# A change to a kernel

A Trainium2 kernel in raw Bass. Each change is traced through the code before it is run; then its result is given, and at the end why.

## The inputs

From the reference program:

~~~python
kernel_name = 'mk_adaln_attn_ffn_d1_seqx_r8_3a2bba'
~~~

The reference program's inputs, by name, type and shape:

~~~text
x: float32 [4, 256, 256]
fside_BxSxS_0: float32 [4, 256, 256]
cond_512: float32 [4, 64]
L0_cond_w: float32 [256]
L0_cond_u: float32 [256]
L0_attn_key: float32 [2, 256, 256]
L0_attn_value: float32 [2, 256, 256]
L0_attn_Wqkv: float32 [768, 256]
L0_attn_bqkv: float32 [768]
L0_attn_Wproj: float32 [256, 256]
L0_attn_bproj: float32 [256]
L0_cond2_w: float32 [256]
L0_cond2_u: float32 [256]
L0_ffn_gate_w: float32 [64, 256]
L0_ffn_gate_bias: float32 [64]
L0_ffn_w1: float32 [64, 64, 256]
L0_ffn_w2: float32 [64, 256, 64]
L0_ffn_shared_up: float32 [256, 256]
L0_ffn_shared_down: float32 [256, 256]
~~~

## The kernel

This version passes the check below. Parts that the changes do not touch are left out, as marked.

~~~python
from contextlib import ExitStack
import concourse.bass as bass
from concourse import mybir
P = 128
B, S, C = 4, 256, 256
TOK = B * S
KC = C // P
H, HD = 16, 16
HB = H // KC
QT = S // P
E, I = 64, 64
G, GT, TOPK = 8, 4, 6
EG = E // G
TILES = E * I // P
SHARED = 256 // P
NT = TILES + SHARED
UNITS = 2 * NT
HEAD = 18
TD = 64
ROLE = 4
STACK = ROLE * HD
MAXROW = 96
HT = 512
SCALE = float(HD) ** 0.5
SLOTS = 3
RING = 4
PRING = 8
BIG = 1.0e30
NONE = -3.0e38
F32 = mybir.dt.float32
F32R = mybir.dt.float32r
I32 = mybir.dt.int32
ALU = mybir.AluOpType
ACT = mybir.ActivationFunctionType
AX_X = mybir.AxisListType.X
V_W1, V_U1, V_W2, V_U2, V_BQ, V_BK, V_BP = (KC * n for n in range(7))
NVEC = 7 * KC
def bass_adaln_attn_ffn(nc, xT, fT, cond, vecs, w_in, w_out, gate_w, bv, gate_bias, tiles, out):
    gates = nc.dram_tensor("gates", (NT, 2, TOK), F32, kind="Internal").ap()
    with ExitStack() as ctx:
        def sb(name, shape, dt=F32):
            return ctx.enter_context(nc.sbuf_tensor(name, shape, dt))
        def sem(name):
            return ctx.enter_context(nc.semaphore(name))
        ps = ctx.enter_context(nc.psum_tensor("ps", [P, 8, 512], F32))
# ... lines 46 to 144 left out
        fwd_ready, bwd_ready, numden_ready, den_ready = sem("fwd_ready"), sem("bwd_ready"), sem("numden_ready"), sem("den_ready")
# ... lines 146 to 150 left out
        t_ready, prob_ready, pv_ready, o_raw_ready = sem("t_ready"), sem("prob_ready"), sem("pv_ready"), sem("o_raw_ready")
        rsum_ready, o_tok_ready, o_ch_ready, x1_ready = sem("rsum_ready"), sem("o_tok_ready"), sem("o_ch_ready"), sem("x1_ready")
        clip2_ready, ex2_ready, lne2_ready, lnsum2_ready, rec2_ready = sem("clip2_ready"), sem("ex2_ready"), sem("lne2_ready"), sem("lnsum2_ready"), sem("rec2_ready")
        hid2_ready, hid_hi_ready, hid_lo_ready = sem("hid2_ready"), sem("hid_hi_ready"), sem("hid_lo_ready")
        gex_ready, route, wful_ready, w_ch_ready = sem("gex_ready"), sem("route"), sem("wful_ready"), sem("w_ch_ready")
        t_hi_ready, t_lo_ready, h_ready, relu_ready = sem("t_hi_ready"), sem("t_lo_ready"), sem("h_ready"), sem("relu_ready")
        sq_ready, act_ready, act_hi_ready, act_lo_ready = sem("sq_ready"), sem("act_ready"), sem("act_hi_ready"), sem("act_lo_ready")
        down_done, res_ready = sem("down_done"), sem("res_ready")
        def slot(b, half):
            return (KC * b + half) % SLOTS
        def turn(b, half):
            return (KC * b + half) // SLOTS + 1
        def bank_s(n):
            return ps[:, n % 2, :].rearrange("p (t k) -> p t k", t=QT)
        def bank_t(n):
            return ps[:, 2 + n % 2, :].rearrange("p (t q) -> p t q", t=QT)
        def bank_o():
            return ps[:, 4, 0:S]
        jobs = [("q", 0), ("k", 0), ("v", 0)]
        for b in range(B):
            nxt, last = b + 1 < B, b > 0
            jobs += [("v", b)] if last else []
            jobs += [("q", b + 1)] if nxt else []
            jobs += [("m", b, 0)]
            jobs += [("ot", b - 1, 0), ("ot", b - 1, 1)] if last else []
            jobs += [("k", b + 1)] if nxt else []
            jobs += [("oc", b - 1), ("proj", b - 1)] if last else []
            jobs += [("m", b, 1)]
            jobs += [("gate", b - 1)] if last else []
            jobs += [("wt", b - 2)] if b > 1 else []
        jobs += [("ot", B - 1, 0), ("ot", B - 1, 1), ("oc", B - 1), ("proj", B - 1), ("wt", B - 2),
                 ("gate", B - 1), ("wt", B - 1)]
        job_no = {job: n for n, job in enumerate(jobs)}
        def job_bank(job):
            return ps[:, 6 + job_no[job] % 2, :]
        def job_begin(eng, job):
            n = job_no[job]
            if n >= 2:
                eng.wait_ge(misc_free[n % 2], n // 2)
        def job_sem(job):
            return misc_full[job_no[job] % 2]
        def job_wait(eng, job):
            n = job_no[job]
            eng.wait_ge(misc_full[n % 2], n // 2 + 1)
        def job_free(job):
            return misc_free[job_no[job] % 2]
        def bank_h(k):
            return ps[:, k, :]
        def bank_acc(oc, half):
            return ps[:, 2 + 2 * oc + half, :]
        def tok(b):
            return slice(b * S, (b + 1) * S)
        block = ctx.enter_context(nc.Block())
        @block.sync
        def _(sp):
            def load_f(b):
                sp.dma_start(f_sb[:, :, tok(b)], fT[:, :, tok(b)]).then_inc(ld_f[b], 16)
            def load_x(b):
                sp.dma_start(x_sb[:, :, tok(b)], xT[:, :, tok(b)]).then_inc(ld_x[b], 16)
            sp.dma_start(vec[:], vecs).then_inc(ld_vec, 16)
            sp.dma_start(cond_sb[:], cond.partition_broadcast(P)).then_inc(ld_vec, 16)
            load_f(0)
# ... lines 213 to 220 left out
            def load_raw(t, k):
                sp.dma_start(raw[:, k], tiles[t]).then_inc(ld_raw[k], 16)
            def load_spread(half, t, k):
                for r in range(2):
                    sp.dma_start(spread[r * (P // 2):(r + 1) * (P // 2), k],
                                 gates[t, r, half * HT:(half + 1) * HT].unsqueeze(0).broadcast_to([P // 2, HT])
                                 ).then_inc(ld_spread[k], 16)
            def store_gates(b):
                sp.wait_ge(w_ch_ready, b + 1)
                sp.dma_start(gates[SHARED:NT, :, tok(b)].rearrange("t r s -> (t r) s"), w_ch[:, tok(b)]).then_inc(st_gates, 16)
            def load_unit(n, half, t, k):
                sp.wait_ge(t_lo_ready, n - RING + 1)
                load_raw(t, k)
                sp.wait_ge(act_ready, n - RING + 1)
                load_spread(half, t, k)
            def load_stack(b, half):
                n = slot(b, half)
                if turn(b, half) > 1:
                    sp.wait_ge(t_ready, HB * (KC * b + half - SLOTS + 1))
                for w in range(2):
                    for m, (part, ready) in enumerate(((qk_hi, qk_hi_ready), (qk_lo, qk_lo_ready))):
                        sp.wait_ge(ready, 4 * b + 2 * w + half + 1)
                        for role in ((m, m + 2), (2 * m, 2 * m + 1))[w]:
                            sp.dma_start((q_st, k_st)[w][role * HD:(role + 1) * HD, n].bitcast(F32),
                                         part[:, w, half].bitcast(F32)).then_inc(ld_stack[n], 16)
            def load_rows(b, half):
                for n, (src, ready) in enumerate(((nmax_hi, nmax_hi_ready), (nmax_lo, nmax_lo_ready))):
                    sp.wait_ge(ready, KC * b + half + 1)
                    dst = q_st[MAXROW + n:MAXROW + n + 1, slot(b, half)]
                    sp.dma_start(dst.rearrange("p h (t q) -> p (h t) q", t=QT).bitcast(F32),
                                 src[:, half, :].bitcast(F32)).then_inc(ld_rows[slot(b, half)], 16)
# ... lines 252 to 255 left out
            sp.dma_start(wo[:], w_out).then_inc(ld_wo, 16)
            sp.dma_start(bvs[:], bv.rearrange("(c p) -> p c", p=P), allow_slow_non_contiguous=True).then_inc(ld_wo, 16)
            load_f(3)
            load_x(3)
            sp.dma_start(gw[:], gate_w).then_inc(ld_gate, 16)
            sp.dma_start(gbb[:], gate_bias.partition_broadcast(P)).then_inc(ld_gate, 16)
            sp.dma_start(gates[0:SHARED].rearrange("t r (c s) -> (t r c) s", s=S), ones[:]).then_inc(st_ones, 16)
            for b in range(B):
                load_rows(b, 0)
                if b + 1 < B:
                    load_stack(b + 1, 0)
                if b + 1 == B:
                    sp.wait_ge(ex_ready, 4 * B)
                    sp.wait_ge(esum_ready, 4 * B)
                    for n in range(RING):
                        load_raw(n, n)
                load_rows(b, 1)
                if b + 1 < B:
                    load_stack(b + 1, 1)
            sp.wait_ge(st_ones, 16)
            sp.wait_ge(lnsum1_ready, B)
            sp.wait_ge(bwd_ready, 8 * B)
            store_gates(0)
            store_gates(1)
            sp.wait_ge(st_gates, 32)
            for n in range(RING):
                load_spread(0, n, n)
            for n in range(RING, HEAD + RING):
                load_unit(n, 0, n, n % RING)
                if n == 8:
                    store_gates(2)
            store_gates(3)
            with sp.Fori(0, (NT - HEAD - RING) // RING) as i:
                for k in range(RING):
                    n = RING * i + HEAD + RING + k
                    load_unit(n, 0, n, (HEAD + k) % RING)
            sp.wait_ge(st_gates, 64)
            with sp.Fori(0, NT // RING) as i:
                for k in range(RING):
                    load_unit(RING * i + NT + k, 1, RING * i + k, (NT + k) % RING)
            for n in range(UNITS - NT % RING, UNITS):
                load_unit(n, 1, n - NT, n % RING)
            for half in range(2):
                for oc in range(KC):
                    sp.wait_ge(res_ready, 2 * half + oc + 1)
                    sp.dma_start(out[:, oc, half * HT:(half + 1) * HT], res[:, oc, half, :]).then_inc(st_out, 16)
            sp.wait_ge(st_out, 16 * 2 * KC)
        @block.gpsimd
        def _(pool):
# ... lines 305 to 309 left out
            def products(b):
                f = f_sb[:, :, tok(b)]
                pool.wait_ge(ld_f[b], 16)
                if b > 0:
                    pool.wait_ge(bwd_ready, 8 * b)
                pool.wait_ge(ex_ready, 4 * b + 1)
                g.tensor_tensor(ekv[:], ex[:, 0], f, ALU.mult).then_inc(pool_pre, 1)
                for n in range(2):
                    pool.wait_ge(ex_ready, 4 * b + (2, 4)[n])
                    g.tensor_tensor(gk[:, n], gk[:, n], ex[:, 0], ALU.subtract).then_inc(pool_pre, 1)
                    pool.wait_ge(pool_pre, 5 * b + 2 * n + 2)
                    g.tensor_tensor(gkv[:, n], gk[:, n], f, ALU.mult).then_inc(pool_pre, 1)
            def sums(b, n, which):
                pool.wait_ge(pool_pre, 5 * b + 2 * n + (3, 2)[which])
                pool.wait_ge(fwd_ready, 8 * b + 4 * n + (4, 2)[which])
                row = 2 * which + n
                g.tensor_tensor(scan[:, row], scan[:, row], (gkv, gk)[which][:, n], ALU.add).then_inc(esum_ready, 1)
            def add_logs1(b):
                pool.wait_ge(ln1_ready, 2 * (b + 1))
                g.tensor_tensor(den1[:], den1[:], ex[:, 3], ALU.add).then_inc(lnsum1_ready, 1)
            def add_logs2(b):
                pool.wait_ge(lne2_ready, 2 * (b + 1))
                g.tensor_tensor(den2[:, b % 3], den2[:, b % 3], ex2[:], ALU.add).then_inc(lnsum2_ready, 1)
            def split_hidden(b):
                pool.wait_ge(hid_hi_ready, b + 1)
                g.tensor_tensor(hid_lo[:, :, tok(b)], hid2[:], hid_hi[:, :, tok(b)].bitcast(F32),
                                ALU.subtract).then_inc(hid_lo_ready, 1)
# ... lines 337 to 358 left out
            def square(n, k):
                pool.wait_ge(relu_ready, n + 1)
                g.tensor_tensor(sq[:, k], relu[:, k], relu[:, k], ALU.mult).then_inc(sq_ready, 1)
# ... lines 362 to 368 left out
        def _(sc):
# ... lines 370 to 377 left out
            a.activation(tex[:], tsum[:], ACT.Exp, scale=-1.0).then_inc(setup_exp, 1)
            def exponentials(b, first, last):
                if b > 0 and first == 0:
                    sc.wait_ge(esum_ready, 4 * b)
                    sc.wait_ge(bwd_ready, 8 * b)
                    sc.wait_ge(lnsum1_ready, b)
                for i in range(first, last):
                    n = (0, 1, 3, 2)[i]
                    sc.wait_ge(clip_ready, 6 * b + (1, 3, 4, 6)[i])
                    a.activation(ex[:, n], clip[:, n], ACT.Exp, scale=1.0 if n < 3 else -1.0).then_inc(ex_ready, 1)
                if last == 4:
                    sc.wait_ge(ex_ready, 4 * b + 3)
                    a.activation(ex[:, 3], ex[:, 3], ACT.Ln, bias=1.0).then_inc(ln1_ready, 1)
            def log_den(b):
                sc.wait_ge(den_ready, 2 * b + 1)
                a.activation(den1[:], den1[:], ACT.Ln).then_inc(ln1_ready, 1)
            def reciprocal1(b):
                sc.wait_ge(lnsum1_ready, b + 1)
                a.activation(den1[:], den1[:], ACT.Exp, scale=-1.0).then_inc(rec1_ready, 1)
            def evacuate_qk(b, w):
                sc.wait_ge(ld_vec, 32)
                if b > 0:
                    for half in range(KC):
                        sc.wait_ge(ld_stack[slot(b - 1, half)], 128 * turn(b - 1, half))
                job = ("qk"[w], b)
                job_wait(sc, job)
                for t in range(KC):
                    u = (V_BQ, V_BK)[w] + t
                    a.activation(qk_hi[:, w, t], job_bank(job)[:, t * S:(t + 1) * S], ACT.Identity,
                                 bias=vec[:, u:u + 1]).then_inc(qk_hi_ready, 1)
            def negate_max(b, half):
                job = ("m", b, half)
                job_wait(sc, job)
                if b > 0:
                    sc.wait_ge(ld_rows[slot(b - 1, half)], 32 * turn(b - 1, half))
                a.activation(nmax_hi[:, half], job_bank(job)[0:H, 0:P], ACT.Copy, scale=-1.0).then_inc(nmax_hi_ready, 1)
            def probabilities(b, first, last):
                for h in range(first, last):
                    n = H * b + h
                    sc.wait_ge(t_ready, n + 1)
                    if n >= PRING:
                        sc.wait_ge(pv_ready, (n - PRING) // 4 + 1)
                    a.activation(prob[:, n % PRING], bank_t(n), ACT.Exp, scale=SCALE).then_inc(prob_ready, 1)
            def evacuate_o(b, grp):
                sc.wait_ge(pv_ready, 4 * b + grp + 1)
                if b > 0:
                    n = job_no[("ot", b - 1, 1)]
                    sc.wait_ge(misc_full[n % 2], n // 2 + 1)
                a.activation(o_raw[:, grp], bank_o(), ACT.Copy).then_inc(o_raw_ready, 1)
            def evacuate_o_ch(b):
                job_wait(sc, ("oc", b))
                if b > 0:
                    n = job_no[("proj", b - 1)]
                    sc.wait_ge(misc_full[n % 2], n // 2 + 1)
                a.activation(o_ch[:], job_bank(("oc", b)).rearrange("p (t q) -> p t q", t=KC), ACT.Copy).then_inc(o_ch_ready, 1)
                sc.wait_ge(o_ch_ready, b + 1)
                sc.sem_inc(job_free(("oc", b)), 1)
            def second_exp(b):
                sc.wait_ge(clip2_ready, b + 1)
                a.activation(ex2[:], ex2[:], ACT.Exp, scale=-1.0).then_inc(ex2_ready, 1)
                sc.wait_ge(den_ready, 2 * b + 2)
                a.activation(den2[:, b % 3], den2[:, b % 3], ACT.Ln).then_inc(lne2_ready, 1)
                sc.wait_ge(ex2_ready, b + 1)
                a.activation(ex2[:], ex2[:], ACT.Ln, bias=1.0).then_inc(lne2_ready, 1)
            def second_rec(b):
                sc.wait_ge(lnsum2_ready, b + 1)
                a.activation(den2[:, b % 3], den2[:, b % 3], ACT.Exp, scale=-1.0).then_inc(rec2_ready, 1)
            def round_hidden(b):
                sc.wait_ge(hid2_ready, b + 1)
                a.activation(hid_hi[:, :, tok(b)], hid2[:], ACT.Copy).then_inc(hid_hi_ready, 1)
            def gate_exp(b):
                job = ("gate", b)
                job_wait(sc, job)
                a.activation(gex[:], job_bank(job)[:, 0:QT * E].rearrange("p (t e) -> p t e", t=QT), ACT.Exp,
                             scale=-1.0).then_inc(gex_ready, 1)
                sc.wait_ge(gex_ready, b + 1)
                sc.sem_inc(job_free(job), 1)
            def evacuate_w(b):
                job_wait(sc, ("wt", b))
                a.activation(w_ch[:, tok(b)], job_bank(("wt", b))[0:E, 0:S], ACT.Copy).then_inc(w_ch_ready, 1)
                sc.wait_ge(w_ch_ready, b + 1)
                sc.sem_inc(job_free(("wt", b)), 1)
            def split_hi(n, k, turns):
                sc.wait_ge(ld_raw[k], 16 * turns)
                if not isinstance(n, int) or n >= RING:
                    sc.wait_ge(down_done, n - RING + 1)
                a.activation(t_hi[:, k], raw[:, k], ACT.Copy).then_inc(t_hi_ready, 1)
            def rectify(n, k):
                sc.wait_ge(h_ready, n + 1)
                if not isinstance(n, int) or n >= 2:
                    sc.wait_ge(sq_ready, n - 1)
                a.activation(relu[:, k], bank_h(k), ACT.Relu).then_inc(relu_ready, 1)
            def round_act(n, k):
                sc.wait_ge(act_ready, n + 1)
                if not isinstance(n, int) or n >= 2:
                    sc.wait_ge(down_done, n - 1)
                a.activation(act_hi[:, k], act[:, k], ACT.Copy).then_inc(act_hi_ready, 1)
            def evacuate_v(b):
                job = ("v", b)
                job_wait(sc, job)
                for t in range(QT):
                    if t == 0:
                        sc.wait_ge(dve_const, 1)
                        if b > 1:
                            sc.wait_ge(pv_ready, 4 * (b - 1))
                    src = job_bank(job)[:, t * C:(t + 1) * C].rearrange("p (h d) -> p h d", d=HD)
                    a.activation(v_aug[:, b % 2, t, :, 0:HD], src, ACT.Copy).then_inc(v_ready, 1)
                sc.wait_ge(v_ready, QT * (b + 1))
                sc.sem_inc(job_free(job), 1)
# ... lines 487 to 495 left out
            for b in range(B):
# ... lines 497 to 521 left out
                if b + 1 == B:
                    split_hi(0, 0, 1)
                    split_hi(1, 1, 1)
                if b > 0:
                    second_exp(b - 1)
                probabilities(b, 6, 7)
                if b > 0:
                    second_rec(b - 1)
                probabilities(b, 7, 8)
                if b + 2 < B:
                    log_den(b + 2)
                evacuate_o(b, 0)
                if b > 0:
                    round_hidden(b - 1)
                if b + 1 == B:
                    probabilities(b, HB, HB + 2)
                if b > 0:
                    gate_exp(b - 1)
                if b + 2 < B:
                    reciprocal1(b + 2)
                evacuate_o(b, 1)
                if b > 1:
                    evacuate_w(b - 2)
            probabilities(B - 1, HB + 2, HB + 4)
            probabilities(B - 1, HB + 4, H)
            evacuate_o(B - 1, 2)
            evacuate_o(B - 1, 3)
            for n in range(HEAD):
                rectify(n, n % 2)
                if n == 1:
                    evacuate_o_ch(B - 1)
                if n == 3:
                    second_exp(B - 1)
                if n == 4:
                    second_rec(B - 1)
                if n == 5:
                    round_hidden(B - 1)
                if n == 6:
                    gate_exp(B - 1)
                if n > 0:
                    round_act(n - 1, (n - 1) % 2)
                split_hi(n + 2, (n + 2) % RING, (n + 2) // RING + 1)
                if n == 3:
                    evacuate_w(B - 2)
                if n == 14:
                    evacuate_w(B - 1)
            with sc.Fori(0, (UNITS - 2 - HEAD) // RING) as i:
                for k in range(RING):
                    n = RING * i + HEAD + k
                    rectify(n, k % 2)
                    round_act(n - 1, (k + 1) % 2)
                    split_hi(n + 2, (HEAD + k + 2) % RING, i + (HEAD + k + 2) // RING + 1)
            for n in range(UNITS - 2, UNITS):
                rectify(n, n % 2)
                round_act(n - 1, (n - 1) % 2)
            round_act(UNITS - 1, 1)
        @block.vector
        def _(dve):
            v = nc.vector
            TT = v.tensor_tensor
# ... lines 582 to 586 left out
            def clips(b):
# ... lines 588 to 591 left out
                f = f_sb[:, :, tok(b)]
                v.tensor_scalar(clip[:, 0], f, 30.0, None, ALU.min).then_inc(clip_ready, 1)
                def raised(n, u):
                    for c in range(KC):
                        v.tensor_scalar(clip[:, 1 + n, c], f[:, c], vec[:, u + c:u + c + 1], 30.0,
                                        ALU.add, ALU.min).then_inc(clip_ready, 1)
                raised(0, V_U1)
                dve.wait_ge(ld_x[b], 16)
                v.tensor_scalar(clip[:, 3], x_sb[:, :, tok(b)], -41.0, None, ALU.max).then_inc(clip_ready, 1)
                raised(1, V_U2)
            dve.wait_ge(ld_vec, 32)
            v.tensor_reduce(tsum[:], cond_sb[:], AX_X, ALU.add).then_inc(tsum_ready, 1)
            dve.wait_ge(setup_exp, 4)
            v.tensor_scalar(tden[:], tex[:], 1.0, None, ALU.add).then_inc(setup_step, 1)
            dve.wait_ge(setup_step, 1)
            v.reciprocal(tf[:], tden[:]).then_inc(setup_step, 1)
# ... lines 608 to 611 left out
            for n in range(2 * KC):
                v.tensor_scalar(decay[:, n], thalf[:], dbase[:, n:n + 1], None, ALU.mult).then_inc(decay_ready, 1)
            clips(0)
            def scans(b, n, which, back):
# ... lines 616 to 624 left out
                for c in range(KC):
# ... lines 626 to 629 left out
                    v.tensor_tensor_scan(dst, decay[:, n * KC + c, b:b + 1].broadcast_to([P, S]), src, 0.0,
                                         ALU.mult, ALU.add).then_inc((fwd_ready, bwd_ready)[back], 1)
            def num_den(b, n, which):
                if n == 0 and b > 0:
# ... lines 634 to 637 left out
                dve.wait_ge(esum_ready, 4 * b + 2 * n + 2 - which)
                dve.wait_ge(bwd_ready, 8 * b + 4 * n + (4, 2)[which])
                row = 2 * which + n
                TT(dst, scan[:, row], scan[:, 4 + row], ALU.add).then_inc(numden_ready, 1)
                if which == 1:
                    dve.wait_ge(numden_ready, 4 * b + 2 * n + 1)
                    v.tensor_scalar(dst, dst, 1e-8, None, ALU.max).then_inc(den_ready, 1)
            def first_sums(which):
                dve.wait_ge(pool_pre, (3, 2)[which])
                dve.wait_ge(fwd_ready, (4, 2)[which])
                row = 2 * which
                TT(scan[:, row], scan[:, row], (gkv, gk)[which][:, 0], ALU.add).then_inc(esum_ready, 1)
            def first_logs():
                dve.wait_ge(ln1_ready, 2)
                TT(den1[:], den1[:], ex[:, 3], ALU.add).then_inc(lnsum1_ready, 1)
            def hidden1(b):
                dve.wait_ge(rec1_ready, b + 1)
                dve.wait_ge(numden_ready, 4 * b + 2)
                if b > 0:
                    job_wait(dve, ("v", b - 1))
                v.scalar_tensor_tensor(hid1[:], num1[:], cfac[:, b:b + 1], den1[:], ALU.mult,
                                       ALU.mult).then_inc(hid1_ready, 1)
            def split_qk(b, w):
                u = (V_BQ, V_BK)[w]
                job = ("qk"[w], b)
                dve.wait_ge(qk_hi_ready, 4 * b + 2 * w + 2)
                for t in range(KC):
                    v.scalar_tensor_tensor(qk_lo[:, w, t], job_bank(job)[:, t * S:(t + 1) * S],
                                           vec[:, u + t:u + t + 1], qk_hi[:, w, t].bitcast(F32), ALU.add,
                                           ALU.subtract).then_inc(qk_lo_ready, 1)
                dve.wait_ge(qk_lo_ready, 4 * b + 2 * w + 2)
                dve.sem_inc(job_free(job), 1)
            def maximum(b, h):
                n = H * b + h
                dve.wait_ge(s_ready, n + 1)
                if b > 1 and h == 0:
                    n2 = job_no[("m", b - 2, 1)]
                    dve.wait_ge(misc_full[n2 % 2], n2 // 2 + 1)
                v.tensor_reduce(mx[:, b % 2, h], bank_s(n), AX_X, ALU.max).then_inc(max_ready, 1)
            def low_max(b, half):
                job = ("m", b, half)
                dve.wait_ge(nmax_hi_ready, KC * b + half + 1)
                v.scalar_tensor_tensor(nmax_lo[:, half], job_bank(job)[0:H, 0:P], -1.0, nmax_hi[:, half].bitcast(F32),
                                       ALU.mult, ALU.subtract).then_inc(nmax_lo_ready, 1)
                dve.wait_ge(nmax_lo_ready, KC * b + half + 1)
                dve.sem_inc(job_free(job), 1)
            def normalise(b, first, last):
                for qt in range(first, last):
                    job = ("ot", b, qt)
                    job_wait(dve, job)
                    src = job_bank(job).rearrange("p (h c) -> p h c", c=32)
                    if b > 0 and qt == 0:
                        n = job_no[("oc", b - 1)]
                        dve.wait_ge(misc_full[n % 2], n // 2 + 1)
                    v.reciprocal(rsum[:, qt], src[:, :, HD]).then_inc(rsum_ready, 1)
                    dve.wait_ge(rsum_ready, QT * b + qt + 1)
                    TT(o_tok[:, qt], src[:, :, 0:HD], rsum[:, qt].unsqueeze(2).broadcast_to([P, H, HD]),
                       ALU.mult).then_inc(o_tok_ready, 1)
                    dve.wait_ge(o_tok_ready, QT * b + qt + 1)
                    dve.sem_inc(job_free(job), 1)
            def residual(b):
                job = ("proj", b)
                job_wait(dve, job)
                if b == 0:
                    dve.wait_ge(bias_sum, 1)
                for c in range(KC):
                    v.scalar_tensor_tensor(x1[:, c, tok(b)], job_bank(job)[:, c * S:(c + 1) * S],
                                           bias[:, c:c + 1], x_sb[:, c, tok(b)], ALU.add,
                                           ALU.add).then_inc(x1_ready, 1)
                dve.wait_ge(x1_ready, KC * (b + 1))
                dve.sem_inc(job_free(job), 1)
                if b > 0:
                    dve.wait_ge(lnsum2_ready, b)
                v.tensor_scalar(ex2[:], x1[:, :, tok(b)], -41.0, None, ALU.max).then_inc(clip2_ready, 1)
            def hidden2(b):
                dve.wait_ge(rec2_ready, b + 1)
                dve.wait_ge(numden_ready, 4 * b + 4)
                if b > 0:
                    dve.wait_ge(hid_hi_ready, b)
                    dve.wait_ge(hid_lo_ready, b)
                    n = job_no[("gate", b - 1)]
                    dve.wait_ge(misc_full[n % 2], n // 2 + 1)
                v.scalar_tensor_tensor(hid2[:], num2[:, b % 3], cfac[:, b:b + 1], den2[:, b % 3], ALU.mult,
                                       ALU.mult).then_inc(hid2_ready, 1)
            def router(b):
                count = [b * ROUTE_STEPS]
                def step(ins):
                    ins.then_inc(route, 1)
                    count[0] += 1
                def settled():
                    dve.wait_ge(route, count[0])
# ... lines 729 to 810 left out
            ROUTE_STEPS = 32
            def split_lo(n, k):
                dve.wait_ge(t_hi_ready, n + 1)
                TT(t_lo[:, k], raw[:, k], t_hi[:, k].bitcast(F32), ALU.subtract).then_inc(t_lo_ready, 1)
# ... lines 815 to 840 left out
            for b in range(B):
# ... lines 842 to 887 left out
                if b == 0:
                    dve.wait_ge(bias_ready, 1)
                    TT(bias[:], ps[:, 4, S:S + KC], vec[:, V_BP:V_BP + KC], ALU.add).then_inc(bias_sum, 1)
                low_max(b, 1)
                if b + 1 == B:
# ... lines 893 to 903 left out
                route_last = router(b - 1) if b > 0 else iter(())
            def gated(n, k, s, turns):
                dve.wait_ge(sq_ready, n + 1)
                dve.wait_ge(ld_spread[s], 32 * turns)
                if not isinstance(n, int) or n >= 2:
                    dve.wait_ge(act_hi_ready, n - 1)
                    dve.wait_ge(act_lo_ready, n - 1)
                TT(act[:, k], sq[:, k], spread[:, s], ALU.mult).then_inc(act_ready, 1)
            def low_act(n, k):
                dve.wait_ge(act_hi_ready, n + 1)
                TT(act_lo[:, k], act[:, k], act_hi[:, k].bitcast(F32), ALU.subtract).then_inc(act_lo_ready, 1)
            def result(half):
                dve.wait_ge(down_done, (half + 1) * NT)
                for oc in range(KC):
                    TT(res[:, oc, half], bank_acc(oc, half), x1[:, oc, half * HT:(half + 1) * HT],
                       ALU.add).then_inc(res_ready, 1)
            for _ in route_last:
                pass
            normalise(B - 1, 0, QT)
            route_last = router(B - 1)
            for n in range(HEAD):
                if n > 0:
                    low_act(n - 1, (n - 1) % 2)
                gated(n, n % 2, n % RING, n // RING + 1)
                split_lo(n + 2, (n + 2) % RING)
                if n == 1:
                    residual(B - 1)
                if n == 3:
                    dve.wait_ge(lne2_ready, 2 * B)
                    TT(den2[:, (B - 1) % 3], den2[:, (B - 1) % 3], ex2[:], ALU.add).then_inc(lnsum2_ready, 1)
                if n == 4:
                    hidden2(B - 1)
                if n == 5:
                    dve.wait_ge(hid_hi_ready, B)
                    TT(hid_lo[:, :, tok(B - 1)], hid2[:], hid_hi[:, :, tok(B - 1)].bitcast(F32),
                       ALU.subtract).then_inc(hid_lo_ready, 1)
                if n >= 6:
                    for _ in range(3):
                        next(route_last, None)
            assert next(route_last, None) is None
            def loop(first, units):
                with dve.Fori(0, units // RING) as i:
                    for k in range(RING):
                        n = RING * i + first + k
                        low_act(n - 1, (first + k + 1) % 2)
                        gated(n, (first + k) % 2, (first + k) % RING, i + (first + k) // RING + 1)
                        split_lo(n + 2, (first + k + 2) % RING)
            loop(HEAD, NT - HEAD)
            for n in range(NT, NT + RING):
                low_act(n - 1, (n - 1) % 2)
                gated(n, n % 2, n % RING, n // RING + 1)
                split_lo(n + 2, (n + 2) % RING)
            result(0)
# ... lines 957 to 963 left out
        def _(pe):
            mm = nc.tensor.matmul
            def project(b, name, first=0, last=KC):
                pe.wait_ge(hid1_ready, b + 1)
                job = (name, b)
# ... lines 969 to 980 left out
            def scores(b, h):
                n = H * b + h
                if h % HB == 0:
                    pe.wait_ge(ld_stack[slot(b, h // HB)], 128 * turn(b, h // HB))
                if n >= 2:
                    pe.wait_ge(max_ready, n - 1)
                for qt in range(QT):
                    last = mm(bank_s(n)[:, qt], q_st[0:MAXROW, slot(b, h // HB), h % HB, qt * P:(qt + 1) * P],
                              k_st[0:MAXROW, slot(b, h // HB), h % HB, :], start=True, stop=True)
                last.then_inc(s_ready, 1)
            def turn_max(b, half):
                job = ("m", b, half)
                job_begin(pe, job)
                pe.wait_ge(max_ready, H * b + HB * (half + 1))
                nc.tensor.transpose(job_bank(job)[0:H, 0:P],
                                    mx[:, b % 2, half * HB:(half + 1) * HB].rearrange("p h t -> p (h t)"),
                                    ident[:]).then_inc(job_sem(job), 1)
            def shifted_scores(b, h):
                n = H * b + h
                if h % HB == 0:
                    pe.wait_ge(ld_rows[slot(b, h // HB)], 32 * turn(b, h // HB))
                if n >= 2:
                    pe.wait_ge(prob_ready, n - 1)
                for kt in range(QT):
                    last = mm(bank_t(n)[:, kt], k_st[0:MAXROW + 2, slot(b, h // HB), h % HB, kt * P:(kt + 1) * P],
                              q_st[0:MAXROW + 2, slot(b, h // HB), h % HB, :], start=True, stop=True)
                last.then_inc(t_ready, 1)
            def keep_busy(b, grp, h):
                n = slot(b, h // HB)
                pe.wait_ge(o_raw_ready, 4 * b + grp)
                for kt in range(QT):
                    mm(ps[:, 4, 0:S], k_st[0:MAXROW, n, h % HB, kt * P:(kt + 1) * P], q_st[0:MAXROW, n, h % HB, :],
                       start=True, stop=True)
            def values(b, grp):
                if 4 * b + grp > 0:
                    pe.wait_ge(o_raw_ready, 4 * b + grp)
                else:
                    pe.wait_ge(bias_sum, 1)
                pe.wait_ge(v_ready, QT * (b + 1))
                pe.wait_ge(prob_ready, H * b + 4 * grp + 4)
                for kt in range(QT):
                    for j in range(4):
                        h = 4 * grp + j
                        last = mm(bank_o()[32 * j:32 * j + 32, :], v_aug[:, b % 2, kt, h, :],
                                  prob[:, (H * b + h) % PRING, kt, :], start=(kt == 0), stop=(kt == QT - 1))
                last.then_inc(pv_ready, 1)
            def turn_out(b, first=0, last=QT):
                pe.wait_ge(o_raw_ready, 4 * (b + 1))
                for qt in range(first, last):
                    job = ("ot", b, qt)
                    job_begin(pe, job)
                    for grp in range(4):
                        done = nc.tensor.transpose(job_bank(job)[:, grp * P:(grp + 1) * P],
                                                   o_raw[:, grp, qt * P:(qt + 1) * P], ident[:])
                    done.then_inc(job_sem(job), 1)
            def turn_normalised(b):
                job = ("oc", b)
                job_begin(pe, job)
                pe.wait_ge(o_tok_ready, QT * (b + 1))
                for c in range(KC):
                    for qt in range(QT):
                        last = nc.tensor.transpose(job_bank(job)[:, c * S + qt * P:c * S + (qt + 1) * P],
                                                   o_tok[:, qt, c * HB:(c + 1) * HB].rearrange("p h d -> p (h d)"), ident[:])
                last.then_inc(job_sem(job), 1)
            def project_out(b):
                job = ("proj", b)
                job_begin(pe, job)
                pe.wait_ge(o_ch_ready, b + 1)
                for t in range(KC):
                    for c in range(KC):
                        last = mm(job_bank(job)[:, t * S:(t + 1) * S], wo[:, c, t * P:(t + 1) * P], o_ch[:, c, :],
                                  start=(c == 0), stop=(c == KC - 1))
                last.then_inc(job_sem(job), 1)
            def gate(b):
                job = ("gate", b)
                job_begin(pe, job)
                pe.wait_ge(ld_gate, 32)
                pe.wait_ge(hid2_ready, b + 1)
                for t in range(QT):
                    for c in range(KC):
                        last = mm(job_bank(job)[:, t * E:(t + 1) * E], hid2[:, c, t * P:(t + 1) * P], gw[:, c, :],
                                  start=(c == 0), stop=(c == KC - 1))
                last.then_inc(job_sem(job), 1)
            def turn_weights(b):
                job = ("wt", b)
                job_begin(pe, job)
                pe.wait_ge(wful_ready, 2 * (b + 1))
                for t in range(QT):
                    last = nc.tensor.transpose(job_bank(job)[0:E, t * P:(t + 1) * P], wful[:, t], ident[:])
                last.then_inc(job_sem(job), 1)
# ... lines 1071 to 1076 left out
            def project_bias():
                pe.wait_ge(ld_wo, 32)
                for t in range(KC):
                    for c in range(KC):
                        done = mm(ps[:, 4, S + t:S + t + 1], wo[:, c, t * P:(t + 1) * P], bvs[:, c:c + 1],
                                  start=(c == 0 and t == 0), stop=(c == KC - 1), skip_group_check=True)
                done.then_inc(bias_ready, 1)
            def second_half(b):
# ... lines 1085 to 1103 left out
                if b > 0:
                    values(b - 1, 3)
            def up(n, half, k, s):
                pe.wait_ge(t_lo_ready, n + 1)
                if not isinstance(n, int) or n >= 2:
                    pe.wait_ge(relu_ready, n - 1)
                for c in range(KC):
                    w_hi, w_lo = (w[:, s, c * P:(c + 1) * P] for w in (t_hi, t_lo))
                    x_hi, x_lo = (x[:, c, half * HT:(half + 1) * HT] for x in (hid_hi, hid_lo))
                    mm(bank_h(k), w_hi, x_hi, start=(c == 0), stop=False)
                    mm(bank_h(k), w_hi, x_lo, start=False, stop=False)
                    last = mm(bank_h(k), w_lo, x_hi, start=False, stop=(c == KC - 1))
                last.then_inc(h_ready, 1)
            def down(n, half, k, s, first=False, final=False):
                pe.wait_ge(act_lo_ready, n + 1)
                for oc in range(KC):
                    w_hi, w_lo = (w[:, s, C + oc * P:C + (oc + 1) * P] for w in (t_hi, t_lo))
                    acc = bank_acc(oc, half)
                    mm(acc, w_hi, act_hi[:, k], start=first, stop=False, skip_group_check=True)
                    mm(acc, w_hi, act_lo[:, k], start=False, stop=False, skip_group_check=True)
                    last = mm(acc, w_lo, act_hi[:, k], start=False, stop=final, skip_group_check=True)
                last.then_inc(down_done, 1)
            scores(0, 0)
            scores(0, 1)
            for b in range(B):
# ... lines 1129 to 1148 left out
                if b == 0:
                    project_bias()
                shifted_scores(b, 5)
                turn_max(b, 1)
                for h in range(6, 8):
                    if b > 0:
                        keep_busy(b, 0, h)
                    shifted_scores(b, h)
                values(b, 0)
                if b + 1 < B:
                    scores(b + 1, 0)
                    scores(b + 1, 1)
                else:
                    shifted_scores(b, HB)
                    shifted_scores(b, HB + 1)
                if b > 0:
                    gate(b - 1)
                values(b, 1)
                if b > 1:
                    turn_weights(b - 2)
            for h in range(HB + 2, H):
                shifted_scores(B - 1, h)
            values(B - 1, 2)
            values(B - 1, 3)
            pe.wait_ge(hid_lo_ready, 2)
            pe.wait_ge(hid_hi_ready, 2)
            pe.wait_ge(max_ready, H * B)
            up(0, 0, 0, 0)
            turn_out(B - 1)
            up(1, 0, 1, 1)
            turn_normalised(B - 1)
            for n in range(2, HEAD):
                up(n, 0, n % 2, n % RING)
                if n == 2:
                    project_out(B - 1)
                    turn_weights(B - 2)
                if n == 6:
                    gate(B - 1)
                if n == 14:
                    turn_weights(B - 1)
                down(n - 2, 0, n % 2, (n - 2) % RING, first=(n == 2))
            with pe.Fori(0, (NT - HEAD) // RING) as i:
                for k in range(RING):
                    n = RING * i + HEAD + k
                    up(n, 0, k % 2, (HEAD + k) % RING)
                    down(n - 2, 0, k % 2, (HEAD + k - 2) % RING)
            pe.wait_ge(hid_lo_ready, B)
            pe.wait_ge(hid_hi_ready, B)
            for n in range(NT, NT + 2):
                up(n, 1, n % 2, n % RING)
                down(n - 2, 0, n % 2, (n - 2) % RING, final=(n == NT + 1))
            for n in range(NT + 2, NT + 2 + RING):
                up(n, 1, n % 2, n % RING)
                down(n - 2, 1, n % 2, (n - 2) % RING, first=(n == NT + 2))
            with pe.Fori(0, (NT - 2 - RING) // RING) as i:
                for k in range(RING):
# ... lines 1205 to 1209 left out
def kernel(**inputs):
# ... lines 1211 to 1213 left out
    def arr(name):
        return np.asarray(inputs[name])
    def chunks(a):
        return np.ascontiguousarray(a.reshape(KC, P, -1).transpose(1, 0, 2))
# ... lines 1218 to 1224 left out
    up = np.concatenate([arr("L0_ffn_shared_up"), arr("L0_ffn_w1").reshape(E * I, C)])
    down = np.concatenate([arr("L0_ffn_shared_down").T, arr("L0_ffn_w2").transpose(0, 2, 1).reshape(E * I, C)])
    up = up.reshape(NT, P, KC, P).transpose(0, 3, 2, 1).reshape(NT, P, C)
# ... lines 1228 to 1241 left out
    args = [nc.dram_tensor(n, a.shape, mybir.dt.from_np(a.dtype), kind="ExternalInput").ap() for n, a in arrays.items()]
    out = nc.dram_tensor("out", (P, KC, TOK), F32, kind="ExternalOutput").ap()
# ... lines 1244 to 1248 left out
~~~

## The check

Each version is built for the chip and then run in the instruction-level simulator with its race detector on. The run must end, and the outputs must be finite and agree with the reference within bounds. A version can fail by a data race, a semaphore race, a deadlock, NaN or inf, wrong values, a read of memory that it has not written, or a refusal by the build. The simulator fills memory that was never written with NaN and refuses most reads of bytes that still belong to an earlier tile.

## Change 1, to the kernel above

~~~diff
--- before.py
+++ after.py
@@ -15,7 +15,10 @@
 SHARED = 256 // P
 NT = TILES + SHARED
 UNITS = 2 * NT
-HEAD = 18
+HEAD = 22
+LEAD = 4
+STEPS = 5
+ALONE = 6
 TD = 64
 ROLE = 4
 STACK = ROLE * HD
@@ -163,7 +166,7 @@
         def bank_s(n):
             return ps[:, n % 2, :].rearrange("p (t k) -> p t k", t=QT)
         def bank_t(n):
-            return ps[:, 2 + n % 2, :].rearrange("p (t q) -> p t q", t=QT)
+            return ps[:, 2 + n % 2 if n < H * B - ALONE else 2, :].rearrange("p (t q) -> p t q", t=QT)
         def bank_o():
             return ps[:, 4, 0:S]
         jobs = [("q", 0), ("k", 0), ("v", 0)]
@@ -176,8 +179,8 @@
             jobs += [("k", b + 1)] if nxt else []
             jobs += [("oc", b - 1), ("proj", b - 1)] if last else []
             jobs += [("m", b, 1)]
+            jobs += [("wt", b - 2)] if b > 1 else []
             jobs += [("gate", b - 1)] if last else []
-            jobs += [("wt", b - 2)] if b > 1 else []
         jobs += [("ot", B - 1, 0), ("ot", B - 1, 1), ("oc", B - 1), ("proj", B - 1), ("wt", B - 2),
                  ("gate", B - 1), ("wt", B - 1)]
         job_no = {job: n for n, job in enumerate(jobs)}
@@ -197,7 +200,7 @@
         def bank_h(k):
             return ps[:, k, :]
         def bank_acc(oc, half):
-            return ps[:, 2 + 2 * oc + half, :]
+            return ps[:, ((3, 5), (2, 4))[half][oc], :]
         def tok(b):
             return slice(b * S, (b + 1) * S)
         block = ctx.enter_context(nc.Block())
@@ -275,14 +278,16 @@
             sp.wait_ge(st_ones, 16)
             sp.wait_ge(lnsum1_ready, B)
             sp.wait_ge(bwd_ready, 8 * B)
+            for n in range(SHARED):
+                load_spread(0, n, n)
             store_gates(0)
             store_gates(1)
             sp.wait_ge(st_gates, 32)
-            for n in range(RING):
+            for n in range(SHARED, RING):
                 load_spread(0, n, n)
             for n in range(RING, HEAD + RING):
                 load_unit(n, 0, n, n % RING)
-                if n == 8:
+                if n == LEAD + 8:
                     store_gates(2)
             store_gates(3)
             with sp.Fori(0, (NT - HEAD - RING) // RING) as i:
@@ -535,35 +540,44 @@
                     round_hidden(b - 1)
                 if b + 1 == B:
                     probabilities(b, HB, HB + 2)
+                if b > 1:
+                    evacuate_w(b - 2)
                 if b > 0:
                     gate_exp(b - 1)
                 if b + 2 < B:
                     reciprocal1(b + 2)
                 evacuate_o(b, 1)
-                if b > 1:
-                    evacuate_w(b - 2)
-            probabilities(B - 1, HB + 2, HB + 4)
-            probabilities(B - 1, HB + 4, H)
-            evacuate_o(B - 1, 2)
-            evacuate_o(B - 1, 3)
-            for n in range(HEAD):
+            for n in range(LEAD):
+                if n == 3:
+                    probabilities(B - 1, HB + 5, HB + 6)
+                    probabilities(B - 1, HB + 6, HB + 7)
+                else:
+                    probabilities(B - 1, HB + 2 + n, HB + 3 + n)
+                if n == 2:
+                    evacuate_o(B - 1, 2)
                 rectify(n, n % 2)
-                if n == 1:
-                    evacuate_o_ch(B - 1)
-                if n == 3:
-                    second_exp(B - 1)
-                if n == 4:
-                    second_rec(B - 1)
-                if n == 5:
-                    round_hidden(B - 1)
-                if n == 6:
-                    gate_exp(B - 1)
                 if n > 0:
                     round_act(n - 1, (n - 1) % 2)
                 split_hi(n + 2, (n + 2) % RING, (n + 2) // RING + 1)
-                if n == 3:
+            probabilities(B - 1, HB + 7, H)
+            evacuate_o(B - 1, 3)
+            for n in range(LEAD, HEAD):
+                rectify(n, n % 2)
+                if n == LEAD + 1:
+                    evacuate_o_ch(B - 1)
+                if n == LEAD + 3:
+                    second_exp(B - 1)
+                if n == LEAD + 4:
+                    second_rec(B - 1)
+                if n == LEAD + 5:
+                    round_hidden(B - 1)
+                if n == LEAD + 6:
+                    gate_exp(B - 1)
+                round_act(n - 1, (n - 1) % 2)
+                split_hi(n + 2, (n + 2) % RING, (n + 2) // RING + 1)
+                if n == LEAD + 3:
                     evacuate_w(B - 2)
-                if n == 14:
+                if n == LEAD + 14:
                     evacuate_w(B - 1)
             with sc.Fori(0, (UNITS - 2 - HEAD) // RING) as i:
                 for k in range(RING):
@@ -917,27 +931,33 @@
                 for oc in range(KC):
                     TT(res[:, oc, half], bank_acc(oc, half), x1[:, oc, half * HT:(half + 1) * HT],
                        ALU.add).then_inc(res_ready, 1)
+            for n in range(LEAD):
+                for _ in range(STEPS):
+                    next(route_last, None)
+                if n > 0:
+                    low_act(n - 1, (n - 1) % 2)
+                gated(n, n % 2, n % RING, n // RING + 1)
+                split_lo(n + 2, (n + 2) % RING)
             for _ in route_last:
                 pass
             normalise(B - 1, 0, QT)
             route_last = router(B - 1)
-            for n in range(HEAD):
-                if n > 0:
-                    low_act(n - 1, (n - 1) % 2)
+            for n in range(LEAD, HEAD):
+                low_act(n - 1, (n - 1) % 2)
                 gated(n, n % 2, n % RING, n // RING + 1)
                 split_lo(n + 2, (n + 2) % RING)
-                if n == 1:
+                if n == LEAD + 1:
                     residual(B - 1)
-                if n == 3:
+                if n == LEAD + 3:
                     dve.wait_ge(lne2_ready, 2 * B)
                     TT(den2[:, (B - 1) % 3], den2[:, (B - 1) % 3], ex2[:], ALU.add).then_inc(lnsum2_ready, 1)
-                if n == 4:
+                if n == LEAD + 4:
                     hidden2(B - 1)
-                if n == 5:
+                if n == LEAD + 5:
                     dve.wait_ge(hid_hi_ready, B)
                     TT(hid_lo[:, :, tok(B - 1)], hid2[:], hid_hi[:, :, tok(B - 1)].bitcast(F32),
                        ALU.subtract).then_inc(hid_lo_ready, 1)
-                if n >= 6:
+                if n >= LEAD + 6:
                     for _ in range(3):
                         next(route_last, None)
             assert next(route_last, None) is None
@@ -1000,7 +1020,7 @@
                 if h % HB == 0:
                     pe.wait_ge(ld_rows[slot(b, h // HB)], 32 * turn(b, h // HB))
                 if n >= 2:
-                    pe.wait_ge(prob_ready, n - 1)
+                    pe.wait_ge(prob_ready, n if n > H * B - ALONE else n - 1)
                 for kt in range(QT):
                     last = mm(bank_t(n)[:, kt], k_st[0:MAXROW + 2, slot(b, h // HB), h % HB, kt * P:(kt + 1) * P],
                               q_st[0:MAXROW + 2, slot(b, h // HB), h % HB, :], start=True, stop=True)
@@ -1161,32 +1181,43 @@
                 else:
                     shifted_scores(b, HB)
                     shifted_scores(b, HB + 1)
+                if b > 1:
+                    turn_weights(b - 2)
                 if b > 0:
                     gate(b - 1)
                 values(b, 1)
-                if b > 1:
-                    turn_weights(b - 2)
-            for h in range(HB + 2, H):
-                shifted_scores(B - 1, h)
-            values(B - 1, 2)
-            values(B - 1, 3)
             pe.wait_ge(hid_lo_ready, 2)
             pe.wait_ge(hid_hi_ready, 2)
             pe.wait_ge(max_ready, H * B)
+            shifted_scores(B - 1, HB + 2)
             up(0, 0, 0, 0)
-            turn_out(B - 1)
+            shifted_scores(B - 1, HB + 3)
             up(1, 0, 1, 1)
-            turn_normalised(B - 1)
-            for n in range(2, HEAD):
+            shifted_scores(B - 1, HB + 4)
+            values(B - 1, 2)
+            up(2, 0, 0, 2)
+            shifted_scores(B - 1, HB + 5)
+            pe.wait_ge(bwd_ready, 8 * B)
+            down(0, 0, 0, 0, first=True)
+            shifted_scores(B - 1, HB + 6)
+            up(3, 0, 1, 3)
+            shifted_scores(B - 1, HB + 7)
+            down(1, 0, 1, 1)
+            values(B - 1, 3)
+            for n in range(LEAD, HEAD):
                 up(n, 0, n % 2, n % RING)
-                if n == 2:
+                if n == LEAD:
+                    turn_out(B - 1)
+                if n == LEAD + 1:
+                    turn_normalised(B - 1)
+                if n == LEAD + 2:
                     project_out(B - 1)
                     turn_weights(B - 2)
-                if n == 6:
+                if n == LEAD + 6:
                     gate(B - 1)
-                if n == 14:
+                if n == LEAD + 14:
                     turn_weights(B - 1)
-                down(n - 2, 0, n % 2, (n - 2) % RING, first=(n == 2))
+                down(n - 2, 0, n % 2, (n - 2) % RING)
             with pe.Fori(0, (NT - HEAD) // RING) as i:
                 for k in range(RING):
                     n = RING * i + HEAD + k
~~~

### Trace

**1. The diff in order.**
- HEAD 18→22; LEAD=4, STEPS=5, ALONE=6 are new.
- `bank_t`: bank 2 only for n ≥ 64−6 = 58.
- `jobs`: `wt(b-2)` now precedes `gate(b-1)`; PE and ScalarE orders move alike.
- `bank_acc`: half 0 in banks 3 and 5, half 1 in 2 and 4.
- SP: `spread` slots 0 and 1 load before the gate stores; `store_gates(2)` moves to n = 12.
- ScalarE, VectorE: units 0..3 interleave with the last attention heads and router(2); later work shifts by LEAD.
- `shifted_scores`: waits `prob_ready >= n` for n > 58.
- PE: heads 10..15 interleave with `up` 0..3 and `down` 0..1.

**2. Constants and loops.** H=16, HB=8, NT=34, UNITS=68. PE loop (34−22)/4 = 3 trips; ScalarE (68−2−22)/4 = 11; VectorE 12//4 = 3; SP (34−22−4)/4 = 2, units 26..33. All are exact. HEAD%4 stays 2, so slots agree: SP first uses (22+0)%4 = 2, and 26%4 = 2. VectorE turn at n=22 is 22//4+1 = 6, right for slot 2. ScalarE `split_hi` at i=0,k=0 takes n=24, slot 0, turns 24//4+1 = 7, right.

**3. Does single-bank `bank_t` collide?** Head 10 is n=58, bank 2; the last user of that bank is n=56. `n > H*B - ALONE` is false at 58, so the wait is 57, meaning exp of n=56 is complete. At n=59 the wait is 59, exp of 58 complete. At n=63 the wait is 63. Each write follows the previous bank-2 read. Closed by `n if n > H * B - ALONE else n - 1`.

**4. Bank 3 under `down(0)`.** Its last attention reader is exp of n=57, which needs `prob_ready` 58 before the first accumulate. PE passes `shifted_scores(B-1, HB+5)`, n=61, waiting for 61, just before. Closed.

**5. Bank 5 under `down(0)`.** Formerly it took no accumulation until half 1. Is there an earlier user? Printed lines name none; the added `pe.wait_ge(bwd_ready, 8 * B)` points to one in the scans. The lines of `scans` and the allocations are partly left out, so whether a read follows the last backward scan cannot be seen. The printed wait covers completion of all 32 increments.

**6. Banks 0, 1, 2 and 4.** `up(0)` writes bank 0 after `pe.wait_ge(max_ready, H * B)`, the last maximum. Half 1 starts in banks 2 and 4 at unit NT; before that PE has waited `prob_ready` 64 in `values(B-1, 3)` and `o_raw_ready` 16 in `turn_out`. No reader remains. `result(0)` reads 3 and 5 while half 1 fills 2 and 4: disjoint banks.

**7. Accumulate flags.** The Trainium skill's PSUM page says the first matmul clears the has-written bits of the whole bank over its quadrants, and later ones add. `down(0, ..., first=True)` starts each of banks 3 and 5 once; `down(1)` and the head's `down(n-2)` have first false. Nothing else starts in banks 3 or 5 before `result(0)`. Sums stay right.

**8. Does the lead deadlock? First trips.** ScalarE n=0: exp 58 needs `t_ready` 59 and `pv_ready` (58−8)//4+1 = 13, which is `values(3,0)`. Then `rectify(0)` needs `up(0)`, issued after head 10. PE head 11 needs `prob_ready` 59, already given. n=1: exp 59, `rectify(1)` on `up(1)`, `round_act(0)` on `act_ready` 1, from `gated(0)`: square 0 and spread slot 0. `split_hi(2)` and `split_hi(3)` need no down. The cycle does not form.

**9. Lead, n=2.** Head 12 waits 60; exp 60 follows. `evacuate_o(3,2)` needs `pv_ready` 15: `values(3,2)` needs `prob_ready` 48+12 = 60 and `o_raw_ready` 14, both earlier. `rectify(2)` needs `up(2)`, with t_lo 3 and relu 1. `split_hi(4)` needs `down_done` 1. PE reaches `down(0)` after head 13, which waits 61 (exp 60, already issued), and `act_lo_ready` 1 comes from VectorE n=1. No cycle.

**10. Lead, n=3.** Exp 61 is followed by exp 62; head 14 waits 62, so it runs between. `up(3)` needs t_lo 4 and relu 2. `split_hi(5)` needs `down_done` 2: `down(1)` follows head 15, which waits 63, given by exp 62, and `act_lo_ready` 2 from VectorE n=2. This is why two exps stand together. Then exp 63, `values(3,3)` at `prob_ready` 64, `evacuate_o(3,3)`. The chain ends.

**11. After the lead.** `up(4)` needs t_lo 5, from VectorE n=2, whose `gated(2)` needs spread slot 2: SP waits `st_gates` 32 for stores 0 and 1, whose weights ScalarE evacuates at b=2 and b=3, before the lead. VectorE finishes the lead's n=3 step, drains router(2), then normalises (`low_act(3)` follows that); `turn_out` on PE follows `up(4)` and `o_raw_ready` 16. `down(2)` needs act_lo 3, present. `turn_normalised` follows `up(5)`, whose t_lo 6 was produced before normalise. Residual at n=5 follows `split_lo(7)`, needing `down_done` 4; `down(3)` precedes `project_out` at n=6. Later exp, hidden and router steps are shifted equally.

**12. Ring reuse.** prob slot of n=58 was n=50, covered by `pv_ready` 13; n=62 needs 14. `sq` slot 0 is rewritten by square 2 after relu 3, which follows `round_act(0)` and thus `act_ready` 1, so `gated(0)` has read it. `act_hi` slot 0 at `round_act(2)` waits `down_done` 1. `t_hi` slot 0 at unit 4 waits the same. Closed.

**13. Job swap.** At b=3 the order is m(3,1), wt(1), gate(2), ot0, ot1. wt begins after proj is freed, gate after `low_max(3,1)` frees m, ot0 after `evacuate_w(1)`, ot1 after `gate_exp(2)`. All helpers compute numbers from `job_no`, so parity follows. `turn_weights(b-2)` now precedes `values(b,1)`: could router(b-2) depend on gate(b-1) or `values(b,1)`? Its generator must be drained before `route_last = router(b - 1)`, after `low_max(b,1)`; the drain lines are left out. No printed VectorE wait before that point needs the two moved jobs.

**14. Early spread.** Slots 0 and 1 read `gates[0:SHARED]`, the ones, after `st_ones` 16. Bytes of `spread` may be shared with earlier buffers; the waits `lnsum1_ready` B and `bwd_ready` 8B still stand before the load, though the weight waits no longer do. Allocations are left out. `store_gates(2)` at n=12 waits evacuation at ScalarE n=7, while SP has units through 12 issued; half 0 uses tokens 0..511 only, so nothing needs it sooner. `st_gates` 32 is met by exactly two stores.

**15. Early relu, sq, act.** They are now written while prob, q_st and k_st live; a shared allocation would break this and cannot be seen. Router temporaries already coexist with `gated` in the former head, and o_raw and o_tok were read there beside unit 0, so those are likely not shared.

**16. Weighing.** No printed line gives a fault. The riskiest access is `down(0)` into bank 5, closed as far as visible by the `bwd_ready` wait, with bank 3 closed by head 13's wait. The tight interleave runs through without a cycle. Residual doubt lies in unseen aliases and a possible race there. A pass is expected.

Verdict before the run: it passes the check (chance of passing: 78 in 100).

### Result

The version passed the check.

## Why change 1 passed

A near version failed with a data race:

~~~text
PsumBankConflict: PSUM bank conflict (core 0): PE WRITE(ps) and the earlier Activation READ(ps) both use PSUM bank 4, partitions 0-31, and nothing orders them: the earlier instruction is Activation instruction #170 and engine PE is only synchronized with Activation instructions through #169.
Prior Instruction I-1150 : ACT Activation wait:S[misc_full1]>=16 out=[dt.float32@o_raw_set+512:[[1024, 128], [1, 256]]] in=[dt.float32@ps_set+2048:[[4096, 128], [1, 256]], 0, 1, 0] func=ActivationFunctionType.Copy  update:S[o_raw_ready]++1
[cut]
~~~

From that version to this one:

~~~diff
--- before.py
+++ after.py
@@ -201,5 +201,5 @@
             return ps[:, k, :]
         def bank_acc(oc, half):
-            return ps[:, 2 + 2 * oc + half, :]
+            return ps[:, ((3, 5), (2, 4))[half][oc], :]
         def tok(b):
             return slice(b * S, (b + 1) * S)
@@ -279,12 +279,14 @@
             sp.wait_ge(lnsum1_ready, B)
             sp.wait_ge(bwd_ready, 8 * B)
+            for n in range(SHARED):
+                load_spread(0, n, n)
             store_gates(0)
             store_gates(1)
             sp.wait_ge(st_gates, 32)
-            for n in range(RING):
+            for n in range(SHARED, RING):
                 load_spread(0, n, n)
             for n in range(RING, HEAD + RING):
                 load_unit(n, 0, n, n % RING)
-                if n == 8:
+                if n == LEAD + 8:
                     store_gates(2)
             store_gates(3)
~~~

The easiest break is `down(0, 0, 0, 0, first=True)`, which now runs between `values(B - 1, 2)` and `values(B - 1, 3)`, while attention still uses banks 2 and 4. `((3, 5), (2, 4))[half][oc]` keeps half 0 out of both.

The near version has `2 + 2 * oc + half`, so half 0 lies in banks 2 and 4. In its message, offset 2048 in rows of 4096 is bank 4, and `o_raw` offset 512 is group 2: the Copy of `evacuate_o(B - 1, 2)`. PE's last ScalarE wait before `down(0)` is `prob_ready` 61, the exp of n = 60. That exp stands just before this Copy on ScalarE, which fits "through #169" against #170. The `o_raw_ready` 15 wait comes only later, in `values(B - 1, 3)`. The PE instruction is cut from the message; it is likely the `down(0)` write for `oc` 1. Bank 2 would have been unsafe too, since heads 13 to 15 use it (not run by itself).

In the passing version bank 3's last exp, n = 57, is behind the wait for 61, and `down` first writes banks 2 and 4 at unit NT, after all attention reads. The deciding rule is in the message, and the PSUM skill page agrees: two engines may not use one bank and quadrant at once.

On a chip. No chip run of this version is shown, and a pass in the simulator leaves that open.

The trace in hindsight. Step 6 decided it: half 1 takes banks 2 and 4 only after `prob_ready` 64 and `o_raw_ready` 16. Steps 3 and 4 close banks 2 and 3, and steps 8 to 10 the interleave. Step 16 ranks bank 5 as the riskiest, though the near run shows the danger in bank 4, which step 6 had covered without naming `evacuate_o(B - 1, 2)` as the live reader during `down(0)`. Steps 5, 13, 14 and 15 rested partly on left-out lines; the pass shows that the simulator found no fault there, without showing the unseen lines.

To carry over. When accumulation is moved ahead of the end of an earlier phase, list each PSUM bank that phase still reads at the new place, and check that the accumulating engine has already waited on the last reader or uses another bank.
